# A change to a kernel

A Trainium2 kernel in raw Bass. Each change is traced through the code before it is run; then its result is given, and at the end why.

## The inputs

From the reference program:

~~~python
kernel_name = 'mk_adaln_d1_jaxref_r4_6d898b'
~~~

The reference program's inputs, by name, type and shape:

~~~text
L0_attn_x: float32 [2, 2048, 256]
L0_attn_qkv_w: float32 [768, 256]
L0_attn_qkv_b: float32 [768]
L0_attn_proj_w: float32 [256, 256]
L0_attn_proj_b: float32 [256]
L0_ffn_gate_w: float32 [8, 256]
L0_ffn_gate_b: float32 [8]
L0_ffn_expert_bias: float32 [8]
L0_ffn_w1: float32 [8, 256, 1024]
L0_ffn_b1: float32 [8, 1024]
L0_ffn_w2: float32 [8, 1024, 256]
L0_ffn_b2: float32 [8, 256]
L0_c: float32 [2, 256]
L0_wmod: float32 [256, 1536]
~~~

## The kernel

This version passes the check below. Parts that the changes do not touch are left out, as marked.

~~~python
from contextlib import ExitStack
import numpy as np
import concourse.bass as bass
from concourse import mybir
ALU = mybir.AluOpType
ACT = mybir.ActivationFunctionType
AX = mybir.AxisListType.X
F32 = mybir.dt.float32
F32R = mybir.dt.float32r
I32 = mybir.dt.int32
U32 = mybir.dt.uint32
P = 128
B, N, D = 2, 2048, 256
H, HD = 16, 16
F, E = 1024, 8
T = B * N // P
TB = N // P
KD = D // P
# ... lines 19 to 23 left out
HEADS = 4
UNITS = B * H // HEADS
CH = 512
CHUNKS = N // CH
STEPS = UNITS * CHUNKS
ROWS = 50
DEN = HEADS * N // P
FT = 256
NT = (B * N) // FT + E - 1
# ... lines 33 to 36 left out
def open_sem(ctx, nc, stage):
    return lambda name: ctx.enter_context(nc.semaphore(f"{stage}_{name}"))
def open_mem(ctx, nc, stage):
    sb = lambda name, shape, dt=F32: ctx.enter_context(nc.sbuf_tensor(f"{stage}_{name}", shape, dt))
    ps = lambda name, shape, dt=F32: ctx.enter_context(nc.psum_tensor(f"{stage}_{name}", shape, dt))
    return sb, ps
def front(nc, g):
    LOTS = 4
    ROUND = B * CHUNKS
    STORES = g.qk_stores
    with ExitStack() as ctx:
        sem = open_sem(ctx, nc, "front")
        sb, ps = open_mem(ctx, nc, "front")
# ... lines 50 to 64 left out
        ones = sb("ones", [P, P])
# ... lines 66 to 69 left out
        st = sb("st", [P, TB, 6])
        rT = sb("rT", [TB, P])
# ... lines 72 to 77 left out
        turned = [g.KS[:].rearrange("p a (u t n) -> p a u t n", u=2, t=2)[:, i] for i in range(2)]
# ... lines 79 to 82 left out
        inverse_rows = [psv[0:TB, 0, 0:P], psx[0:TB, 1, 256:256 + P]]
        s_c, s_wa, s_wb, s_wq, s_cols = sem("s_c"), sem("s_wa"), sem("s_wb"), sem("s_wq"), sem("s_cols")
        s_wp = sem("s_wp")
        s_x = [sem(f"s_x{i}") for i in range(LOTS)]
# ... lines 87 to 118 left out
        def _(sp):
            xd = g.x.rearrange("b (t p) d -> p (b t) d", p=P)
            def load_x(i):
                lot = slice(i * T // LOTS, (i + 1) * T // LOTS)
# ... lines 123 to 166 left out
        def _(pool):
            nc.gpsimd.memset(g.ident[:], 0.0).then_inc(set_up, 1)
            pool.wait_ge(set_up, 1)
            nc.gpsimd.affine_select(out=g.ident[:], in_=g.ident[:], compare_op=ALU.not_equal, fill=1.0, base=0,
                                    pattern=[[-1, P]], channel_multiplier=1).then_inc(set_up, 1)
            nc.gpsimd.memset(ones[:], 1.0 / D).then_inc(set_up, 1)
# ... lines 173 to 175 left out
            for n, (at, col) in enumerate(((0, 0), (64, 0), (32, 1), (96, 1))):
                pool.wait_ge(minus_set, n + 1)
                nc.gpsimd.memset(minus[at:at + HD, col:col + 1], -1.0).then_inc(minus_set, 1)
# ... lines 179 to 184 left out
        def _(act):
            act.wait_ge(s_c, 16)
            nc.scalar.activation(cs[:, 0, :], cT[:].rearrange("p k b -> p (k b)"), ACT.Exp, scale=-1.0).then_inc(s_exp, 1)
            def row(b):
                act.wait_ge(squared, b + 1)
                nc.scalar.activation(g.sd[:, 0, b * TB:(b + 1) * TB], g.sd[:, 1, b * TB:(b + 1) * TB], ACT.Sqrt
# ... lines 191 to 245 left out
        def _(dve):
            n_small = [0]
            def then(ins):
                n_small[0] += 1
                ins.then_inc(small, 1)
                dve.wait_ge(small, n_small[0])
# ... lines 252 to 255 left out
            def statistics(b, first, last):
                for t in range(first, last):
                    if t % (T // LOTS) == 0:
                        dve.wait_ge(s_x[(b * TB + t) // (T // LOTS)], 16)
                    ins = nc.vector.bn_stats(st[:, t, :], g.X[:, b * TB + t, :])
                ins.then_inc(stats, 1)
            def aggregate(b):
                dve.wait_ge(stats, 2 * b + 2)
                for t in range(TB):
                    ins = nc.vector.bn_aggr(g.mv[:, b * TB + t, :], st[:, t, :])
                ins.then_inc(aggregated, 1)
                dve.wait_ge(aggregated, b + 1)
                nc.vector.tensor_scalar_add(g.sd[:, 1, b * TB:(b + 1) * TB], g.mv[:, b * TB:(b + 1) * TB, 1], EPS
                                            ).then_inc(squared, 1)
            def invert(b):
                part = slice(b * TB, (b + 1) * TB)
# ... lines 272 to 279 left out
            def spread_scale(b):
                for k in range(KD):
                    last = nc.vector.tensor_scalar_mul(spread[:, k, b, :], ones[:], scale[:, k, b:b + 1])
                last.then_inc(spread_set, 1)
            def make_weights(b, n):
                dve.wait_ge(x_products, n)
                mean = psx[:].rearrange("p a n -> p (a n)")[:, 0:QKV]
                for k in range(KD):
                    last = nc.vector.scalar_tensor_tensor(wf[b][:, k, :], wq[:, k, :], scale[:, k, b:b + 1], mean,
                                                          ALU.mult, ALU.subtract)
# ... lines 290 to 295 left out
            def first_row():
                dve.wait_ge(inverses, 1)
                dve.wait_ge(set_up, 2)
                for t in range(CH // P):
                    last = nc.vector.tensor_scalar(diagonal[:, t, :], g.ident[:], g.rs[:, t:t + 1], float(D),
                                                   ALU.mult, ALU.mult)
# ... lines 302 to 336 left out
            for q in range(ROUND):
# ... lines 338 to 372 left out
                if q == 6:
# ... lines 374 to 378 left out
                    nc.vector.scalar_tensor_tensor(g.K[0][:], g.K[0][:].bitcast(F32), minus[:, 1:2], first_keys,
                                                   ALU.mult, ALU.add)
                    dve.wait_ge(high_queries, 1)
                    nc.vector.scalar_tensor_tensor(g.QM[0][:], g.QM[0][:].bitcast(F32), minus[:, 0:1], g.QS[:],
                                                   ALU.mult, ALU.add)
        @block.tensor
        def _(pe):
# ... lines 386 to 388 left out
            at = 384
            for j in range(2):
                for m in range(KD):
                    for k in range(KD):
                        last = nc.tensor.matmul(psx[:, 1, at:at + B], wmod_a[:, k, j * D + m * P:j * D + (m + 1) * P],
                                                csT[:, k, :], start=k == 0, stop=k == KD - 1)
                    at += B
# ... lines 396 to 409 left out
            def inverse_row(b):
                pe.wait_ge(inverses, b + 1)
                nc.tensor.matmul(inverse_rows[b], g.rs[:, b * TB:(b + 1) * TB], g.ident[:],
# ... lines 413 to 447 left out
            nc.tensor.matmul(psq[:, 1, 1, :], ones[:], diagonal.rearrange("p t n -> p (t n)"), start=True, stop=True
# ... lines 449 to 481 left out
def load_keys(eng, g, stage, unit, done):
    rows = g.qkT[1, bass.ds(unit * 4 * HD, 4 * HD), :].rearrange("(a h e) n -> h e a n", a=2, h=2)
    for hh in range(2):
        for at in (0, HD, 2 * HD):
            eng.dma_start(stage[64 * hh + at:64 * hh + at + HD, :, :], rows[hh]).then_inc(done, 16)
def load_queries(eng, g, unit, c, done):
    rows = g.qkT[0, bass.ds(unit * 4 * HD, 4 * HD), c * CH:(c + 1) * CH].rearrange("(a h e) n -> h e a n", a=2, h=2)
    for hh in range(2):
        for at in (0, HD, 2 * HD):
            eng.dma_start(g.QS[64 * hh + at:64 * hh + at + HD, :, :], rows[hh]).then_inc(done, 16)
# ... lines 492 to 511 left out
def attention(nc, g):
# ... lines 513 to 527 left out
    with ExitStack() as ctx:
        sem = open_sem(ctx, nc, "att")
        sb, ps = open_mem(ctx, nc, "att")
# ... lines 531 to 577 left out
        def pair_tile(s, at):
            return FIRST + (PAIR_TILES + 1) * s + at + 1
        def pair_bank(r, at):
            return (FIRST + (PAIR_TILES + 1) * r + at) % 2
        def pair_number(s, at, shift):
            return PAIR_TILES + 2 * EARLY + PAIR_TILES * s + at - (1 if at > shift else 0) + 1
# ... lines 584 to 601 left out
        def _(sp):
# ... lines 603 to 605 left out
            def fill_rows(s):
                size = g.hs.shape[0] * g.hs.shape[1] // (STEPS * P)
                part = g.hs.rearrange("(n p r) d -> n p (r d)", n=STEPS, p=P)[bass.ds(s, 1)].rearrange("o p x -> (o p) x")
                sp.dma_start(part.rearrange("p (a x) -> p a x", x=512),
                             zero[:].unsqueeze(1).to_broadcast([P, size // 512, 512])).then_inc(filled, 16)
            def load_first_heads():
                sp.wait_ge(g.inverses_out, 16 * 4 * (UNITS // B))
                for c in range(CHUNKS):
                    for dst, src in ((g.KS[:], g.outs_of), (g.scales[0], g.scales_of)):
# ... lines 615 to 637 left out
            load_keys(sp, g, g.KS, 1, keys_in)
# ... lines 639 to 646 left out
            def step(it, r, last):
# ... lines 648 to 655 left out
                if r in (CHUNKS, BODY) and not (last and r == CHUNKS):
                    hold(keys_split, 2 * (2 * it + r // CHUNKS))
                    load_keys(sp, g, g.KS, 2 * it + 1 + r // CHUNKS, keys_in)
# ... lines 659 to 684 left out
        def _(pool):
# ... lines 686 to 700 left out
            nc.gpsimd.memset(g.KS[:], -1.0).then_inc(stage_set, 1)
# ... lines 702 to 729 left out
            def split_keys(unit, i):
# ... lines 731 to 734 left out
                nc.gpsimd.tensor_copy(K[i][:], g.KS[:]).then_inc(high_keys, 1)
                pool.wait_ge(high_keys, unit)
                pool.sem_inc(g.tick_pool)
                low_keys(nc, pool, K[i], g.KS, keys_split, 2 * (unit - 1))
# ... lines 739 to 744 left out
            def step(it, r, last):
# ... lines 746 to 754 left out
                if last and r == CHUNKS + 2:
                    pool.wait_ge(g.first_in, 16 * 2 * CHUNKS)
                    for c in range(CHUNKS):
                        cols = slice(c * CH, (c + 1) * CH)
                        nc.gpsimd.tensor_mul(g.KS[:, :, cols], g.KS[:, :, cols], g.scales[0][:, :, cols]
# ... lines 760 to 767 left out
            for b in range(B):
                gate = g.mod[:, b:b + 1, 0, :]
                nc.gpsimd.tensor_mul(g.wpg[:, b, :, :], wp, gate.to_broadcast([P, KD, D])).then_inc(weights_gated, 1)
            pool.wait_ge(vector_set, B)
            for b in range(B):
                x = g.X[:, b * TB:(b + 1) * TB, :]
                nc.gpsimd.tensor_add(x, x, g.gated[:, b:b + 1, :].to_broadcast([P, TB, D]))
# ... lines 775 to 777 left out
        def _(pe):
# ... lines 779 to 799 left out
            def next_pair(s, r, it, last, at, ahead, n):
                shift = shift_at(r, last)
                number = pair_number(s, at, shift)
                if at == shift + 2:
                    pe.wait_ge(shifts_out, s + 2)
                else:
                    pe.wait_ge(maxima, number - (1 if at == shift + 1 else 2) + AHEAD)
                pair_product(pair_bank(r, at), r + ahead, it, n)
# ... lines 808 to 814 left out
            def value_products(s, r, it, j, half):
                if half == 0:
                    pe.wait_ge(exps, score_tile(s, HEADS * j + HEADS - 1) + HELD)
                if j == 0 and half == 0:
# ... lines 819 to 821 left out
                cols = slice(half * CH // 2, (half + 1) * CH // 2)
                for h in range(HEADS):
                    last = nc.tensor.matmul(PV[32 * h:32 * h + VW, cols], VU[r // CHUNKS % 2][:, j, h, :],
                                            probs[:, j % SLOTS, h, cols], start=j == 0 and half == 0,
                                            stop=j == KT - 1 and half == 1, tile_position=(0, 32 * h))
                if half == 1:
# ... lines 828 to 891 left out
                act.wait_ge(pv_groups, steps_done(s + 1))
                if r >= 2:
                    act.wait_ge(g.stored[r % 2], OUTS * (4 * it + r // 2))
                nc.scalar.copy(g.sums[:, r % 2, :], PV[:]).then_inc(sums_out, 1)
            over_steps(act, step)
        @block.vector
        def _(dve):
            def reduce_pair(number, bank, r, n):
                qt, ab, kc = n // 8, n // 4 % 2, n % 4
                at = HEADS * qt + 2 * ab
                dve.wait_ge(max_products, number)
                nc.vector.reduce_max(mx[:, r % 2, at:at + 2, kc], PM[bank][:], AX).then_inc(maxima, 1)
            def row_maximum(s, r, pairs):
                if not (isinstance(s, int) and s == 0):
                    dve.wait_ge(shifts_ready, s)
                dve.wait_ge(maxima, pairs + AHEAD)
                nc.vector.reduce_max(m16[:], mx[:, r % 2, :, :], AX).then_inc(row_maxima, 1)
            dve.sem_inc(maxima, AHEAD)
            for n in range(PAIR_TILES):
                reduce_pair(n + 1, n % 2, 0, n)
            row_maximum(0, 0, PAIR_TILES)
            for n in range(2 * EARLY):
                reduce_pair(PAIR_TILES + 2 + n, (PAIR_TILES + 1 + n) % 2, 1, n)
            def invert(it, done):
                unit = 2 * it + done - 1
                dve.wait_ge(g.den_in, 16 * (unit + 1))
                dve.wait_ge(g.inverses_out, 16 * 4 * unit)
                dve.sem_inc(g.tick_dve)
                nc.vector.reciprocal(g.inv[:], g.den[:]).then_inc(g.inverted, 1)
            def step(it, r, last):
                s = BODY * it + r
                final = last and r == BODY - 1
                issued = 0
                for j in range(KT):
                    for ab in range(2):
                        ahead = 1 if j < KT - EARLY else 2
                        if ahead == 1 and not final or ahead == 2 and not (last and r >= BODY - 2):
                            n = 2 * (j + EARLY) + ab if ahead == 1 else 2 * (j - KT + EARLY) + ab
                            reduce_pair(pair_tile(s, issued), pair_bank(r, issued), r + ahead, n)
                            issued += 1
                    if j == KT - EARLY - 1 and not final:
                        row_maximum(s + 1, r + 1, PAIR_TILES * (s + 2))
                    if j == SHIFT_GROUP and not final:
                        issued += 1
                    if j == SHIFT_GROUP and r in (CHUNKS, BODY):
                        invert(it, r // CHUNKS)
            over_steps(dve, step)
            gated = [0]
            def then(ins):
                gated[0] += 1
                ins.then_inc(gating, 1)
                dve.wait_ge(gating, gated[0])
            dve.wait_ge(queries_split, 2 * (STEPS - 1))
            for b in range(B):
                mod = g.mod[:, b, :, :]
                nc.vector.tensor_scalar_add(mod[:, 2, :], mod[:, 2, :], 1.0)
                for n, j in enumerate((0, 3)):
                    gate = mod[:, j, :]
                    then(nc.vector.scalar_tensor_tensor(mag[:, n, :], gate, -1.0, gate, ALU.mult, ALU.max))
                    then(nc.vector.tensor_scalar_max(mag[:, n, :], mag[:, n, :], 0.25))
                    then(nc.vector.tensor_scalar(gate, gate, 0.0, 2.0, ALU.is_ge, ALU.mult))
                    last = nc.vector.scalar_tensor_tensor(gate, gate, -1.0, mag[:, n, :], ALU.add, ALU.mult)
                last.then_inc(gates_set, 1)
                dve.wait_ge(gates_set, b + 1)
                nc.vector.tensor_mul(g.gated[:, b, :], g.gated[:, b, :], mod[:, 0, :]).then_inc(vector_set, 1)
def piece(w, c):
    n = w.shape[1] // PIECES
    return w[:, c * n:(c + 1) * n, :]
def tail(nc, g):
    LT = CH // P
    LOTS = B * CHUNKS
    ROUNDS = [(2 * r, 2 * r + 2) for r in range(LOTS // 2 - 1)] + [(LOTS - 2, LOTS - 1), (LOTS - 1, LOTS)]
    RT = 2 * LT
    RING = 4
    KS = B * N // FT
    with ExitStack() as ctx:
        sem = open_sem(ctx, nc, "tail")
        sb, ps = open_mem(ctx, nc, "tail")
        gw = sb("gw", [P, KD, E])
        bias = sb("bias", [P, 3, E])
# ... lines 972 to 978 stand in the diff
        lg = sb("lg", [P, RT, E])
        best = sb("best", [P, RT])
# ... lines 981 to 987 stand in the diff
        distance = sb("distance", [P, E])
        table_of = sb("table_of", [P, T])
        more = sb("more", [P, E, KS])
        tiles = sb("tiles", [P, E])
        end = sb("end", [P, E])
        past = sb("past", [P, 2, NT, E - 1])
        table = sb("table", [P, 2, NT])
        normal = [a[:].rearrange("p a (t d) -> p (a t) d", d=D) for a in (g.QS, g.sums)]
        hT = [sb(f"hT{i}", [P, 2, KD, P]) for i in range(2)]
        psy = [ps(f"psy{i}", [P, 2, D]) for i in range(RING)]
        pst = [ps(f"pst{i}", [P, 2, KD, P]) for i in range(2)]
        psg = ps("psg", [P, CH])
        psr = ps("psr", [P, CH])
        logits_out = psg[:, 0:RT * E].rearrange("p (t e) -> p t e", e=E)
        ranks_all = psr[:, 0:RT * E].rearrange("p (t e) -> p t e", e=E)
        totals_out = psr[:, 256:256 + E]
        s_par, s_set = sem("s_par"), sem("s_set")
        lot_in = [sem(f"lot_in{i}") for i in range(CHUNKS)]
        scaled, products, added, stats = sem("scaled"), sem("products"), sem("added"), sem("stats")
        aggregated, squared, roots, small = sem("aggregated"), sem("squared"), sem("roots"), sem("small")
        scales_ready, normalised, products_by, h_ready = [
            sem(n) for n in "scales_ready normalised products_by h_ready".split()]
        turned, turned_copied, logits, logits_taken = [
            sem(n) for n in "turned turned_copied logits logits_taken".split()]
        hot_set, sofar_set, ranks, slots_set, totals = [
            sem(n) for n in "hot_set sofar_set ranks slots_set totals".split()]
        block = ctx.enter_context(nc.Block())
        def lot(i):
            return slice(i * LT, (i + 1) * LT)
        def of_round(r):
            return slice(LT * ROUNDS[r][0], LT * ROUNDS[r][1])
        def size(r):
# ... lines 1020 to 1025 stand in the diff
        def _(sp):
            sp.dma_start(gw[:], g.gwT.rearrange("(k p) n -> p k n", p=P)).then_inc(s_par, 16)
            sp.dma_start(bias[:, 0, :], g.gate_b.partition_broadcast(P)).then_inc(s_par, 16)
            sp.dma_start(bias[:, 1, :], g.expert_bias.partition_broadcast(P)).then_inc(s_par, 16)
            sp.dma_start(row[:], g.row.partition_broadcast(P)).then_inc(s_par, 16)
            for par in range(2):
                sp.wait_ge(g.stored[par], 16 * (HEADS + 1) * STEPS // 2)
            load_denominators(sp, g, UNITS - 1)
            sp.dma_start(g.w1_first, g.first_weights[0].rearrange("p (k f) -> p k f", k=KD)).then_inc(g.in_w1, 16)
            sp.wait_ge(g.inverted, UNITS)
            store_inverses(sp, g, UNITS - 1)
            sp.wait_ge(g.inverses_out, 16 * 4 * UNITS)
            for c in range(CHUNKS):
                cols = slice(c * CH, (c + 1) * CH)
                sp.wait_ge(products, 2 * (c + 1))
                for dst, src in ((g.KS[:], g.outs_of), (g.scales[1], g.scales_of)):
                    sp.dma_start(dst[:, :, cols], src[D:2 * D, cols].rearrange("(k p) n -> p k n", p=P)
                                 ).then_inc(lot_in[c], 16)
            sp.dma_start(g.w2_first, g.first_weights[1].rearrange("p (k d) -> p k d", k=KF)).then_inc(g.in_w2, 16)
            sp.wait_ge(s_par, 64)
            for c in range(CHUNKS):
                sp.wait_ge(lot_in[c], 32)
# ... lines 1048 to 1058 stand in the diff
                for t in range(LT * ROUNDS[r][0], LT * ROUNDS[r][1]):
                    nc.gpsimd.indirect_dma_start(g.hs, bass.IndirectOffsetOnAxis(g.slot[:, t:t + 1], 0), g.H2[:, t, :],
                                                 None).then_inc(g.scattered, 16)
        @block.scalar
        def _(act):
            def root(i):
                act.wait_ge(squared, i + 1)
                nc.scalar.activation(g.sd[:, 0, lot(i)], g.sd[:, 1, lot(i)], ACT.Sqrt).then_inc(roots, 1)
            def normalise(i):
                act.wait_ge(scales_ready, i + 1)
                if i == 1:
                    for par in range(2):
                        act.wait_ge(g.stored[par], 16 * (HEADS + 1) * STEPS // 2)
                if i >= 2:
                    act.wait_ge(products_by, i - 1)
                for t in range(LT):
                    at = LT * i + t
                    ins = nc.scalar.activation(normal[i % 2][:, t, :], g.X[:, at, :], ACT.Identity,
                                               bias=lift[:, at:at + 1], scale=g.rs[:, at:at + 1])
                ins.then_inc(normalised, 1)
            def copy_turned(n):
                act.wait_ge(turned, n + 1)
                if n >= 2:
                    act.wait_ge(logits, n - 1)
                nc.scalar.copy(hT[n % 2][:], pst[n % 2][:]).then_inc(turned_copied, 1)
            for i in range(LOTS + 1):
                if i < LOTS:
                    root(i)
                    normalise(i)
                if i:
                    for n in (2 * i - 2, 2 * i - 1):
                        copy_turned(n)
                if i == CHUNKS:
                    act.wait_ge(g.in_w1, 16)
                    for c in range(PIECES):
                        nc.scalar.copy(piece(g.w1_part[0], c), piece(g.w1_first, c)).then_inc(g.w1_hi, 1)
                if i == CHUNKS + 2:
                    act.wait_ge(g.in_w2, 16)
                    for c in range(PIECES):
                        nc.scalar.copy(piece(g.w2_part[0], c), piece(g.w2_first, c)).then_inc(g.w2_hi, 1)
        @block.vector
        def _(dve):
            n_small = [0]
            def then(ins):
                n_small[0] += 1
                ins.then_inc(small, 1)
                dve.wait_ge(small, n_small[0])
            def scale_heads(c):
                dve.wait_ge(lot_in[c], 32)
                cols = slice(c * CH, (c + 1) * CH)
                nc.vector.tensor_mul(g.KS[:, :, cols], g.KS[:, :, cols], g.scales[1][:, :, cols]).then_inc(scaled, 1)
            def add(i):
                for n in (2 * i, 2 * i + 1):
                    dve.wait_ge(products, n + 1)
                    x = g.X[:, 2 * n:2 * n + 2, :]
                    nc.vector.tensor_add(x, x, psy[n % RING][:]).then_inc(added, 1)
            def statistics(i):
                if i:
                    dve.wait_ge(aggregated, i)
                for t in range(LT):
                    dve.wait_ge(added, 2 * i + t // 2 + 1)
                    nc.vector.bn_stats(st[:, t, :], g.X[:, LT * i + t, :]).then_inc(stats, 1)
                dve.wait_ge(stats, LT * (i + 1))
                for t in range(LT):
                    ins = nc.vector.bn_aggr(g.mv[:, LT * i + t, :], st[:, t, :])
                ins.then_inc(aggregated, 1)
                dve.wait_ge(aggregated, i + 1)
                nc.vector.tensor_scalar_add(g.sd[:, 1, lot(i)], g.mv[:, lot(i), 1], EPS).then_inc(squared, 1)
            def invert(i):
                sd, v, inv = [g.sd[:, n, lot(i)] for n in range(3)]
                dve.wait_ge(roots, i + 1)
                dve.wait_ge(squared, i + 1)
                then(nc.vector.reciprocal(inv, sd))
                then(nc.vector.tensor_mul(inv, inv, v))
                then(nc.vector.tensor_add(inv, inv, sd))
                then(nc.vector.tensor_scalar_mul(inv, inv, 0.5))
                then(nc.vector.reciprocal(g.rs[:, lot(i)], inv))
                nc.vector.scalar_tensor_tensor(lift[:, lot(i)], g.mv[:, lot(i), 0], -1.0, g.rs[:, lot(i)],
                                               ALU.mult, ALU.mult).then_inc(scales_ready, 1)
            def modulate(i):
                b = i // CHUNKS
                dve.wait_ge(normalised, i + 1)
                over = lambda j: g.mod[:, b, j:j + 1, :].to_broadcast([P, LT, D])
                nc.vector.tensor_mul(g.H2[:, lot(i), :], normal[i % 2], over(2)).then_inc(products_by, 1)
                dve.wait_ge(products_by, i + 1)
                nc.vector.tensor_add(g.H2[:, lot(i), :], g.H2[:, lot(i), :], over(1)).then_inc(h_ready, 1)
            def over_t(a, r):
                return a.unsqueeze(1).to_broadcast([P, size(r), E])
            def choose(r):
                n = size(r)
                top = best[:, 0:n].unsqueeze(2).to_broadcast([P, n, E])
                dve.wait_ge(logits, 2 * ROUNDS[r][1])
                nc.vector.tensor_add(lg[:, 0:n, :], logits_out[:, 0:n, :], over_t(bias[:, 2, :], r)).then_inc(logits_taken, 1)
                dve.wait_ge(logits_taken, r + 1)
                then(nc.vector.reduce_max(best[:, 0:n], lg[:, 0:n, :], AX))
                then(nc.vector.tensor_tensor(eq[:, 0:n, :], lg[:, 0:n, :], top, ALU.is_equal))
                then(nc.vector.tensor_tensor(eq[:, 0:n, :], eq[:, 0:n, :], over_t(rev, r), ALU.mult))
# ... lines 1156 to 1164 stand in the diff
                then(nc.vector.tensor_add(place[:, 0:n, :], ranks_all[:, 0:n, :], over_t(base_row, r)))
                then(nc.vector.tensor_mul(place[:, 0:n, :], place[:, 0:n, :], hot[:, of_round(r), :]))
                then(nc.vector.reduce_sum(slotf[:, of_round(r)], place[:, 0:n, :], AX))
                nc.vector.tensor_copy(g.slot[:, of_round(r)], slotf[:, of_round(r)]).then_inc(slots_set, 1)
            for i in range(LOTS + 3):
                if i < LOTS:
                    add(i)
                    statistics(i)
                if i == 1:
                    dve.wait_ge(s_par, 64)
                    then(nc.vector.tensor_add(bias[:, 2, :], bias[:, 0, :], bias[:, 1, :]))
                for r in ends(i - 3):
                    settle(r)
                for r in ends(i - 2):
                    choose(r)
                if i == 0:
                    dve.wait_ge(g.den_in, 16 * UNITS)
                    dve.wait_ge(g.inverses_out, 16 * 4 * (UNITS - 1))
                    nc.vector.reciprocal(g.inv[:], g.den[:]).then_inc(g.inverted, 1)
                if 1 <= i <= LOTS:
                    modulate(i - 1)
                if i < LOTS:
                    invert(i)
                if CHUNKS - 3 <= i < LOTS - 3:
                    scale_heads(i - CHUNKS + 3)
            dve.wait_ge(totals, 1)
            then(nc.vector.tensor_tensor(more[:], totals_out.unsqueeze(2).to_broadcast([P, E, KS]),
                                         first.unsqueeze(1).to_broadcast([P, E, KS]), ALU.is_gt))
            then(nc.vector.reduce_sum(tiles[:], more[:], AX))
            then(nc.vector.tensor_tensor_scan(end[:], ones[:, 0:E], tiles[:], 0.0, ALU.mult, ALU.add))
            then(nc.vector.tensor_tensor(past[:, 0, :, :], end[:, 0:E - 1].unsqueeze(1).to_broadcast([P, NT, E - 1]),
                                         number.unsqueeze(2).to_broadcast([P, NT, E - 1]), ALU.is_le))
            then(nc.vector.tensor_mul(past[:, 1, :, :], past[:, 0, :, :],
                                      tiles[:, 0:E - 1].unsqueeze(1).to_broadcast([P, NT, E - 1])))
            then(nc.vector.reduce_sum(table[:], past[:], AX))
            nc.vector.tensor_copy(g.which[:], table[:, 0, :])
            then(nc.vector.tensor_sub(table[:, 1, :], number, table[:, 1, :]))
            then(nc.vector.scalar_tensor_tensor(table[:, 1, :], table[:, 0, :], float(KS), table[:, 1, :],
                                                ALU.mult, ALU.add))
            nc.vector.tensor_copy(g.blk[:], table[:, 1, :])
            then(nc.vector.tensor_sub(distance[:], end[:], tiles[:]))
            then(nc.vector.scalar_tensor_tensor(distance[:], distance[:], float(FT), base_row, ALU.mult, ALU.subtract))
            then(nc.vector.tensor_mul(moved[:], hot[:], distance[:].unsqueeze(1).to_broadcast([P, T, E])))
            then(nc.vector.reduce_sum(table_of[:], moved[:], AX))
            then(nc.vector.tensor_add(slotf[:], slotf[:], table_of[:]))
# ... lines 1210 to 1228 stand in the diff
                for t in range(2):
                    for c in range(KD):
                        last = nc.tensor.transpose(pst[n % 2][:, t, c, :], g.H2[:, 2 * n + t, c * P:(c + 1) * P],
                                                   g.ident[:])
                last.then_inc(turned, 1)
            def gate(n):
                pe.wait_ge(turned_copied, n + 1)
                r, first_lot = round_of(n // 2)
                if first_lot and n % 2 == 0:
                    pe.wait_ge(logits_taken, r)
                for t in range(2):
                    at = 2 * n + t - LT * ROUNDS[r][0]
                    for c in range(KD):
                        last = nc.tensor.matmul(logits_out[:, at, :], hT[n % 2][:, t, c, :], gw[:, c, :],
                                                start=c == 0, stop=c == KD - 1)
                last.then_inc(logits, 1)
            def rank(r):
                n = size(r)
# ... lines 1247 to 1275 stand in the diff
def experts(nc, g):
    SUB = FT // P
    HPAIRS = KF // 2
    with ExitStack() as ctx:
        sem = open_sem(ctx, nc, "ffn")
        sb, ps = open_mem(ctx, nc, "ffn")
        w1 = g.H2[:, 0:KF, :].rearrange("p (k x) d -> p k (x d)", k=KD)
        w2 = g.H2[:, KF:2 * KF, :]
        w1_part = [g.w1_part, [g.K[1][:, i, :].rearrange("p (k x) -> p k x", k=KD) for i in range(2)]]
        w2_part = [g.w2_part, [g.K[0][:, i, :].rearrange("p (f d) -> p f d", f=KF) for i in range(2)]]
        b1 = [sb(f"b1_{i}", [P, KF]) for i in range(2)]
        b2 = [sb(f"b2_{i}", [P, D]) for i in range(2)]
        KS = g.KS[:].rearrange("p a n -> p (a n)")
        hid = KS[:, 0:KF * FT].rearrange("p (f n) -> p f n", f=KF)
        rows = [KS[:, KF * FT + i * SUB * D:KF * FT + (i + 1) * SUB * D].rearrange("p (s d) -> p s d", s=SUB)
                for i in range(2)]
        hid_part = [sb(f"hid_{part}", [P, KF, FT], F32R) for part in ("hi", "lo")]
        hT = [[g.QM[i][:, part, :].rearrange("p (k n) -> p k n", k=KD) for part in range(2)] for i in range(2)]
        y = [g.QS[:, i, :].rearrange("p (s d) -> p s d", s=SUB) for i in range(2)]
        pst = [ps(f"pst{i}", [P, KD, FT]) for i in range(2)]
        psh = [ps(f"psh{i}", [P, 2, FT]) for i in range(4)]
        psy = [ps(f"psy{i}", [P, SUB, D]) for i in range(2)]
        in_w1, in_w2 = g.in_w1, g.in_w2
        in_b1 = [sem(f"in_b1_{i}") for i in range(2)]
        in_b2 = [sem(f"in_b2_{i}") for i in range(2)]
        in_rows = [sem(f"in_rows{i}") for i in range(2)]
        w1_hi, w2_hi = g.w1_hi, g.w2_hi
        w1_lo, w2_lo = sem("w1_lo"), sem("w2_lo")
        turned, hT_hi, hT_lo = sem("turned"), sem("hT_hi"), sem("hT_lo")
        layer1 = sem("layer1")
        hidden = sem("hidden")
        hid_hi, hid_lo = sem("hid_hi"), sem("hid_lo")
        layer2, y_ready = sem("layer2"), sem("y_ready")
        stored = [sem(f"stored{i}") for i in range(2)]
        block = ctx.enter_context(nc.Block())
        def over_tiles(eng, tile):
            rounds = (NT - 4) // 2
            for k in range(2):
                tile(k, k % 2, k // 2)
            with eng.Fori(1, 1 + rounds) as i:
                for par in range(2):
                    tile(2 * i + par, par, i)
            for k in range(2 + 2 * rounds, NT):
                tile(k, k % 2, k // 2)
        def there(k, n):
            return not isinstance(k, int) or 0 <= k + n < NT
        @block.sync
        def _(sp):
            def hold(semaphore, value):
                sp.wait_ge(semaphore, value)
                sp.sem_inc(g.tick_sp)
            def load(k, par, i):
                at = sp.value_load(g.blk[0:1, k:k + 1] if isinstance(k, int) else g.blk[0:1, bass.ds(k, 1)],
                                   min_val=0, max_val=E * (B * N // FT) - 1)
                e = sp.value_load(g.which[0:1, k:k + 1] if isinstance(k, int) else g.which[0:1, bass.ds(k, 1)],
                                  min_val=0, max_val=E - 1)
                def load_rows():
                    hold(turned, k + 1)
                    sp.dma_start(rows[par], g.hs.rearrange("(k s p) d -> k p s d", s=SUB, p=P)[bass.ds(at, 1)]
                                 .rearrange("o p s d -> p (o s) d")).then_inc(in_rows[par], 16)
                if not there(k, -1):
                    hold(g.scattered, 16 * T)
                load_rows()
                if there(k, -1):
                    hold(w1_lo, PIECES * (k + 1))
                    sp.dma_start(w1[:], g.w1[bass.ds(e, 1)].rearrange("o (k p) f -> p (o k) f", p=P)).then_inc(in_w1, 16)
                hold(hidden, KF * (k + 1))
                sp.dma_start(b1[par][:], g.b1T[bass.ds(e, 1)].rearrange("o p k -> p (o k)")).then_inc(in_b1[par], 16)
                if there(k, -1):
                    hold(w2_lo, PIECES * (k + 1))
                    sp.dma_start(w2[:], g.w2[bass.ds(e, 1)].rearrange("o (k p) d -> p (o k) d", p=P)).then_inc(in_w2, 16)
                hold(y_ready, k + 1)
                sp.dma_start(b2[par][:], g.b2[bass.ds(e, 1)].rearrange("o d -> (o d)").partition_broadcast(P)
                             ).then_inc(in_b2[par], 16)
            over_tiles(sp, load)
        @block.gpsimd
        def _(pool):
            def split(k, par, i):
                if not there(k, -1):
                    return
# ... lines 1356 to 1409 left out
        def _(dve):
# ... lines 1411 to 1420 left out
            def add_bias(k, par, n):
# ... lines 1422 to 1424 left out
                nc.vector.tensor_add(y[par], psy[par][:], b2[par][:].unsqueeze(1).to_broadcast([P, SUB, D])
# ... lines 1426 to 1452 left out
        def _(pe):
            PARTS = ((0, 0), (0, 1), (1, 0))
            def turn(k, par, n):
                pe.wait_ge(in_rows[par], 16 * n)
                for s in range(SUB):
                    for c in range(KD):
                        last = nc.tensor.transpose(pst[par][:, c, s * P:(s + 1) * P],
                                                   rows[par][:, s, c * P:(c + 1) * P], g.ident[:])
                last.then_inc(turned, 1)
            pe.sem_inc(turned, AHEAD)
            pe.sem_inc(layer2, 1)
            turn(0, 0, 1)
            def tile(k, par, i):
# ... lines 1466 to 1476 left out
                if there(k, 1):
                    turn(k + 1, 1 - par, i + 1 + par)
# ... lines 1479 to 1481 left out
                for s in range(SUB):
                    for f in range(KF):
                        if s == 0:
                            pe.wait_ge(hid_lo, HPAIRS * (k + 1) + f // 2 + 1)
                        for a, b in PARTS:
                            last = nc.tensor.matmul(psy[par][:, s, :], hid_part[a][:, f, s * P:(s + 1) * P],
# ... lines 1488 to 1491 left out
def combine(nc, g):
    FLIGHT = 8
    with ExitStack() as ctx:
        sem = open_sem(ctx, nc, "comb")
        sb, ps = open_mem(ctx, nc, "comb")
# ... lines 1497 to 1509 left out
        def _(dve):
            for t in range(T):
                b = t // TB
# ... lines 1513 to 1526 left out
def build(nc, ins, consts, out):
# ... lines 1528 to 1537 left out
    g.hs = nc.dram_tensor("routed_rows", (E * B * N, D), F32, kind="Internal").ap()
    g.ys = nc.dram_tensor("expert_rows", (NT * FT, D), F32, kind="Internal").ap()
    g.first_weights = nc.dram_tensor("first_weights", (2, P, KD * F), F32, kind="Internal").ap()
    with ExitStack() as ctx:
        sb, _ = open_mem(ctx, nc, "all")
# ... lines 1543 to 1550 left out
        g.tick_sp, g.tick_pool, g.tick_act, g.tick_dve = [
            ctx.enter_context(nc.semaphore(n)) for n in "tick_sp tick_pool tick_act tick_dve".split()]
        with ExitStack() as inner:
            g.H2 = inner.enter_context(nc.sbuf_tensor("H2", [P, T, D], F32))
            g.V = g.H2[:].rearrange("p t d -> p (t d)").rearrange("p (o t e) -> p o t e", o=B * PAIRS, t=TB)
# ... lines 1556 to 1558 left out
            g.KS = inner.enter_context(nc.sbuf_tensor("KS", [P, 2, N], F32))
# ... lines 1560 to 1565 left out
            g.wpg = isb("wpg", [P, B, KD, D])
# ... lines 1567 to 1590 left out
def routing_row():
    more = FT * np.arange(B * N // FT)
    more[0] = -1
    return np.concatenate([E - np.arange(E), B * N * np.arange(E), more, np.arange(NT)]).astype(np.float32)
def kernel(L0_attn_x, L0_attn_qkv_w, L0_attn_qkv_b, L0_attn_proj_w, L0_attn_proj_b, L0_ffn_gate_w, L0_ffn_gate_b,
# ... lines 1596 to 1600 left out
    laid = {
# ... lines 1602 to 1605 left out
        "b1T": np.asarray(L0_ffn_b1).reshape(E, KF, P).transpose(0, 2, 1), "w2": L0_ffn_w2, "b2": L0_ffn_b2,
# ... lines 1607 to 1621 left out
~~~

## The check

Each version is built for the chip and then run in the instruction-level simulator with its race detector on. The run must end, and the outputs must be finite and agree with the reference within bounds. A version can fail by a data race, a semaphore race, a deadlock, NaN or inf, wrong values, a read of memory that it has not written, or a refusal by the build. The simulator fills memory that was never written with NaN and refuses most reads of bytes that still belong to an earlier tile.

## Change 1, to the kernel above

~~~diff
--- before.py
+++ after.py
@@ -972,7 +972,7 @@
         row = sb("row", [P, g.row.shape[-1]])
         rev, base_row, first, number = [row[:, a:b] for a, b in (
             (0, E), (E, 2 * E), (2 * E, 2 * E + KS), (2 * E + KS, 2 * E + KS + NT))]
-        below = sb("below", [P, P])
+        from_here = sb("from_here", [P, P])
         ones = sb("ones", [P, P])
         st = sb("st", [P, LT, 6])
         lift = sb("lift", [P, T])
@@ -981,7 +981,9 @@
         eq = sb("eq", [P, RT, E])
         hot = sb("hot", [P, T, E])
         sofar = sb("sofar", [P, len(ROUNDS) + 1, E])
-        inside = sb("inside", [P, E])
+        hot_now = sb("hot_now", [P, E * RT])
+        upto = sb("upto", [P, E * RT])
+        going_on = [sb(f"going_on{n}", [P, E * LT * (n + 1)]) for n in range(2)]
         place = sb("place", [P, RT, E])
         slotf = sb("slotf", [P, T])
         moved = sb("moved", [P, T, E])
@@ -1020,6 +1022,8 @@
             return LT * (ROUNDS[r][1] - ROUNDS[r][0])
         def round_of(i):
             return [(r, i == a) for r, (a, b) in enumerate(ROUNDS) if a <= i < b][0]
+        def counted(r):
+            return upto[:, 0:E * size(r)].rearrange("p (e t) -> p e t", e=E)
         def ends(i):
             return [r for r, (a, b) in enumerate(ROUNDS) if b == i + 1]
         @block.sync
@@ -1048,11 +1052,16 @@
         @block.gpsimd
         def _(pool):
             nc.gpsimd.memset(ones[:], 1.0).then_inc(s_set, 1)
-            nc.gpsimd.memset(below[:], 1.0).then_inc(s_set, 1)
+            nc.gpsimd.memset(from_here[:], -1.0).then_inc(s_set, 1)
             nc.gpsimd.memset(sofar[:, 0, :], 0.0).then_inc(sofar_set, 1)
-            pool.wait_ge(s_set, 2)
-            nc.gpsimd.affine_select(out=below[:], in_=below[:], compare_op=ALU.is_ge, fill=0.0, base=-1,
-                                    pattern=[[1, P]], channel_multiplier=-1).then_inc(s_set, 1)
+            for n in range(2):
+                nc.gpsimd.memset(going_on[n][:], 1.0).then_inc(s_set, 1)
+            pool.wait_ge(s_set, 4)
+            nc.gpsimd.affine_select(out=from_here[:], in_=from_here[:], compare_op=ALU.is_ge, fill=0.0, base=0,
+                                    pattern=[[-1, P]], channel_multiplier=1).then_inc(s_set, 1)
+            for n in range(2):
+                starts = going_on[n][:].rearrange("p (e t) -> p e t", e=E)[:, :, 0:1]
+                nc.gpsimd.memset(starts, 0.0).then_inc(s_set, 1)
             for r in range(len(ROUNDS)):
                 pool.wait_ge(h_ready, ROUNDS[r][1])
                 pool.wait_ge(slots_set, r + 1)
@@ -1156,9 +1165,15 @@
                 then(nc.vector.reduce_max(best[:, 0:n], eq[:, 0:n, :], AX))
                 nc.vector.tensor_tensor(hot[:, of_round(r), :], over_t(rev, r), top, ALU.is_equal).then_inc(hot_set, 1)
                 dve.wait_ge(hot_set, r + 1)
-                then(nc.vector.reduce_sum(inside[:], hot[:, of_round(r), :].rearrange("p t e -> p e t"), AX))
+                by_expert = hot[:, of_round(r), :].rearrange("p t e -> p e t")
+                then(nc.vector.tensor_copy(hot_now[:, 0:E * n].rearrange("p (e t) -> p e t", e=E), by_expert))
+                if r:
+                    dve.wait_ge(ranks, r)
+                dve.wait_ge(s_set, 7)
+                then(nc.vector.tensor_tensor_scan(upto[:, 0:E * n], going_on[n // LT - 1][:], hot_now[:, 0:E * n], 0.0,
+                                                  ALU.mult, ALU.add))
                 dve.wait_ge(sofar_set, r + 1)
-                nc.vector.tensor_add(sofar[:, r + 1, :], sofar[:, r, :], inside[:]).then_inc(sofar_set, 1)
+                nc.vector.tensor_add(sofar[:, r + 1, :], sofar[:, r, :], counted(r)[:, :, n - 1]).then_inc(sofar_set, 1)
             def settle(r):
                 n = size(r)
                 dve.wait_ge(ranks, r + 1)
@@ -1210,19 +1225,18 @@
             nc.vector.tensor_copy(g.result[:], slotf[:]).then_inc(small, 1)
         @block.tensor
         def _(pe):
-            def project(i):
-                b, c = i // CHUNKS, i % CHUNKS
+            def project(i, half):
+                b, c, n = i // CHUNKS, i % CHUNKS, 2 * i + half
                 if b:
                     pe.wait_ge(scaled, c + 1)
-                for n in (2 * i, 2 * i + 1):
-                    if n >= RING:
-                        pe.wait_ge(added, n - RING + 1)
-                    for t in range(2):
-                        at = (2 * n + t) % TB
-                        for k in range(KD):
-                            last = nc.tensor.matmul(psy[n % RING][:, t, :], g.KS[:, k, at * P:(at + 1) * P],
-                                                    g.wpg[:, b, k, :], start=k == 0, stop=k == KD - 1)
-                    last.then_inc(products, 1)
+                if n >= RING:
+                    pe.wait_ge(added, n - RING + 1)
+                for t in range(2):
+                    at = (2 * n + t) % TB
+                    for k in range(KD):
+                        last = nc.tensor.matmul(psy[n % RING][:, t, :], g.KS[:, k, at * P:(at + 1) * P],
+                                                g.wpg[:, b, k, :], start=k == 0, stop=k == KD - 1)
+                last.then_inc(products, 1)
             def turn(n):
                 if n >= 2:
                     pe.wait_ge(turned_copied, n - 1)
@@ -1247,29 +1261,32 @@
                 h = hot[:, of_round(r), :]
                 ranks_out = ranks_all[:, 0:n, :]
                 pe.wait_ge(hot_set, r + 1)
-                pe.wait_ge(sofar_set, r + 1)
+                pe.wait_ge(sofar_set, r + 2)
                 if r:
                     pe.wait_ge(slots_set, r)
-                nc.tensor.matmul(ranks_out, below[:], h, start=True, stop=False)
-                for lag in range(1, n):
-                    nc.tensor.matmul(ranks_out[:, lag:, :], ones[:], h[:, 0:n - lag, :], start=False, stop=False)
+                nc.tensor.matmul(ranks_out, from_here[:], h, start=True, stop=False)
+                nc.tensor.matmul(ranks_out, ones[:], counted(r).rearrange("p e t -> p t e"), start=False, stop=False)
                 nc.tensor.matmul(ranks_out, ones[:], sofar[:, r:r + 1, :].to_broadcast([P, n, E]),
                                  start=False, stop=True).then_inc(ranks, 1)
-            project(0)
-            project(1)
+            for i in range(2):
+                for half in range(2):
+                    project(i, half)
             pe.wait_ge(s_par, 64)
-            pe.wait_ge(s_set, 3)
+            pe.wait_ge(s_set, 5)
             for i in range(LOTS + 1):
+                if i + 2 < LOTS:
+                    project(i + 2, 0)
+                if i < LOTS:
+                    pe.wait_ge(h_ready, i + 1)
+                    turn(2 * i)
+                    turn(2 * i + 1)
+                if i + 2 < LOTS:
+                    project(i + 2, 1)
                 for r in ends(i - 1):
                     rank(r)
                 if i < LOTS:
-                    pe.wait_ge(h_ready, i + 1)
-                    for n in (2 * i, 2 * i + 1):
-                        turn(n)
-                    for n in (2 * i, 2 * i + 1):
-                        gate(n)
-                if i + 2 < LOTS:
-                    project(i + 2)
+                    gate(2 * i)
+                    gate(2 * i + 1)
             pe.wait_ge(sofar_set, len(ROUNDS) + 1)
             pe.wait_ge(slots_set, len(ROUNDS))
             nc.tensor.matmul(totals_out, ones[:], sofar[:, len(ROUNDS), :], start=True, stop=True).then_inc(totals, 1)
~~~

### Trace

1. The hunks in order.
   - `below` becomes `from_here`, same [P, P] shape.
   - `inside` is dropped. `hot_now`, `upto` [P, 64] and `going_on[0]` [P, 32], `going_on[1]` [P, 64] are new.
   - `counted(r)` is a view of `upto` as [P, E, n].
   - GpSimd setup: `from_here` starts at -1.0, two new memsets, a changed `affine_select`, two strided memsets of zero. `s_set` ends at 7 instead of 3.
   - DVE `choose`: copy into `hot_now`, waits on `ranks` and `s_set`, a scan into `upto`, and a `sofar` update from the scan's last column.
   - PE `project` is split into halves. `rank` uses three matmuls and waits for `sofar_set` r + 2. The main loop is reordered.

2. Constants: LT = 4, LOTS = 8, RING = 4, ROUNDS = (0,2), (2,4), (4,6), (6,7), (7,8). Sizes n are 8, 8, 8, 4, 4. `ends` fires at lots 1, 3, 5, 6, 7.

3. Space. `inside` gives back 32 bytes; the new tensors take 256 + 256 + 128 + 256 = 896, so growth is 864 bytes per partition. The tail's tensors come to roughly 12 KB. `experts` opens its own context with `hid_part` alone at 16 KB and is a separate stack scope, so the tail does not appear to set the peak. The total cannot be formed from what is printed.

4. GpSimd setup. Increments 1 to 4 are `ones`, `from_here`, `going_on[0]`, `going_on[1]`; the `sofar` memset uses another semaphore. `pool.wait_ge(s_set, 4)` therefore orders every memset before the in-place select and the strided zeroing. Those give 5, 6, 7.

5. Can the PE's `pe.wait_ge(s_set, 5)` be met by a strided memset instead of the select? All three come from one queue. The Trainium skill (TensorE page) calls GPSIMD per-Q7 strict FIFO, and its GPSIMD page completes an instruction only when all eight cores are done. Each core finishes its share of the select before its share of the memset, so the fifth increment is the select's. The DVE waits for 7, which needs every increment. No ambiguous count remains.

6. Values of `from_here`: the condition is p - j >= 0, keep -1, else 0. The matmul gives out[m] = -sum over k >= m of h[k, t, e].

7. The scan. The kernel's own `end` scan, with `ones` and `tiles`, is a running sum, so the form is state * data0 + data1. `going_on` is 0 at t = 0 of each expert and 1 elsewhere, in (e t) order. For n = 8 the index `n // LT - 1` is 1, width 64; for n = 4 it is 0, width 32. Both match `E * n`. `hot_now` is filled in the same order from `by_expert`. The result is the inclusive count over tiles up to t, within each partition and expert.

8. The sum in `rank`: ones times `counted` gives the whole-tile total through tile t; subtracting rows k >= m of tile t leaves earlier tiles plus rows k < m. The removed version computed exactly that with `below` and the lag loop. Adding `sofar[:, r]` supplies earlier rounds. `sofar[r+1]` adds `counted(r)[:, :, n - 1]`, the full sum over the round, which is what `inside` held. Small integers and -1 are exact in fp32.

9. Legality. The rhs `counted(r).rearrange("p e t -> p t e")` is [P, n, E] with element steps 1 and n, partitions in dim 0, matching `ranks_out`. `start=True` is only on the first matmul, and all three write the same columns of `psr`. No `totals_out` value is live yet, so clearing the bank's bits does no harm. The scan's operands are all F32 in SBUF from partition 0.

10. Hazards on `hot_now`. The copy goes through `then`, which waits for completion before the scan. The scan also goes through `then`, so the next round's copy cannot overtake its read.

11. Hazards on `upto`. Writer: the scan; readers: the DVE add and the PE. `rank(r)` waits `sofar_set` r + 2: one from the GpSimd memset, then r + 1 DVE adds, each issued after its scan was waited for. At r = 0 that is 2, at r = 4 it is 6, and six increments exist. For overwriting, `choose(r)` waits `ranks` r, the last matmul of `rank(r-1)`; matmuls complete in program order. This closes on that wait.

12. Does the new `ranks` wait close a cycle? `choose` runs at DVE trips 3, 5, 7, 8, 9 and `settle` at 4, 6, 8, 9, 10, with `settle` first in a trip. At trips 8 and 9, `settle(2)` and `settle(3)` have already waited for ranks 3 and 4, so the wait adds nothing.

13. PE order, first trips. `project(0)`, `project(1)` use n = 0..3 with no ring wait. Trip 0: `project(2, 0)`, n = 4, waits added 1, from DVE trip 0. Then h_ready 1 needs `modulate(0)` at DVE trip 1, whose `add(1)` needs products 4, already issued. Trip 0's n = 5 waits added 2. No loop.

14. Middle trip 2: `project(4, 0)` waits scaled 1 (DVE trip 1) and added 5 (DVE trip 2). h_ready 3 comes at DVE trip 3, after `choose(0)`, which needs logits 4 from PE trips 0 and 1. Then `project(4, 1)`, then `rank(0)`, whose inputs come from that `choose(0)`. DVE trip 4 wants products 10 and then ranks 1: both lie before trip 2's gates and need nothing from DVE trip 4.

15. Turns ahead of rank: `turn(5)` waits turned_copied 4, i.e. copies 0..3; copy 3 needs logits 2, from earlier gates. `hT` stays protected by `act.wait_ge(logits, n - 1)`, since gates still follow turns in order.

16. Last trips. PE trip 7: h_ready 8 from DVE trip 8, after `settle(2)` (rank(2) at PE trip 6) and `choose(3)` (logits 14, trip 6). `rank(3)` then has hot_set 4, sofar_set 5, slots_set 3. The gates wait logits_taken 4, also given. PE trip 8: `rank(4)` needs `choose(4)` at DVE trip 9, which has ranks 4 and logits 16. It drains.

17. `psy` halves: each n owns one full bank, guarded by `added`; `KS` reuse still hangs on `products`, which still counts n in order. Both halves repeat the `scaled` wait.

18. No fault was found. The riskiest new access is the PE's read of `upto`, closed by `pe.wait_ge(sofar_set, r + 2)` on one side and `dve.wait_ge(ranks, r)` on the other. The remaining doubt is unprinted allocation. The forecast is that the version passes.

Verdict before the run: it passes the check (chance of passing: 90 in 100).

### Result

The version passed the check. It also gave the right result on a Trainium2 chip.

## Why change 1 passed

A near version failed with a data race:

~~~text
RaceCondition: Single-core race (core 0)
WRITE(tail_upto) without proper synchronization with prior op READ(tail_upto) which is PE instruction #8697, but this WRITE is only synchronized with PE instructions through #8695.
Prior Instruction I-16633 :  PE Matmult out=[dt.float32@tail_psr_set:[[512, 128], [1, 32]]] in=[dt.float32@tail_upto_set:[[64, 128], [1, 4], [4, 8]], dt.float32@tail_ones_set:[[128, 128], [1, 128]]] start_tensor_calc=False stop_tensor_calc=False tile_size=(128, 128) tile_position=(0, 0) 
[cut]
~~~

From that version to this one:

~~~diff
--- before.py
+++ after.py
@@ -1262,5 +1262,5 @@
                 ranks_out = ranks_all[:, 0:n, :]
                 pe.wait_ge(hot_set, r + 1)
-                pe.wait_ge(sofar_set, r + 1)
+                pe.wait_ge(sofar_set, r + 2)
                 if r:
                     pe.wait_ge(slots_set, r)
~~~

The place where it could most easily have broken is the PE's read of `upto` in `rank(r)`. `choose(r)` signals `hot_set` before its copy and scan, so `pe.wait_ge(hot_set, r + 1)` does not order that read after the scan. `pe.wait_ge(sofar_set, r + 2)` does: the GpSimd memset gives one increment, and the DVE add of `choose(r)`, issued after the scan has been waited for, gives number r + 2.

The near version waited only for r + 1, which covers `sofar[:, r]` but not this round's scan. For r = 0 to 3 the turns before `rank(r)` wait for `h_ready` 3, 5, 7 and 8, each raised by `modulate` after `choose(r)` in the same DVE trip. `rank(4)`, in the loop's last trip, has no such wait.

The message fits that place: a PE read of `upto` with pattern `[1, 4], [4, 8]` (n = 4), and a scan write synchronised only through #8695, likely the last gate matmul, whose `logits` count `choose(4)` awaits. #8697 is then the second matmul of `rank(4)`; the message names no round, so this is likely.

The rule comes from the code and the message: a wait that is to order a read after a write should count that write's own increment or one issued after the write has been waited for. In the kernel before change 1 the PE read no scan result, so r + 1 sufficed.

The trace in hindsight. The forecast was right. Step 11 decided it: it counted the memset plus r + 1 DVE adds and tied the read of `upto` to `sofar_set` r + 2. The trace did not note that r + 2 is decisive only for `rank(4)`; earlier rounds are also ordered through `h_ready`. Step 3 left the space total open because allocations are left out; the pass settles that this build fits. Step 7 inferred the scan's form from the kernel's own `end` scan, and the passing values bear it out. Step 5's FIFO argument agrees with the simulator pass, which proves nothing about the chip by itself; the reported chip run gave the right result.

To carry over. When a matmul starts to read a buffer that another engine fills after an already awaited signal, count the semaphore to an increment issued after that fill has been waited for, and test the last loop trip, where waits that protected earlier rounds by chance may be absent.
